# Four-block network with expert routing, gated delta recurrence and chosen-token attention

A Trainium2 kernel in Tile, and a series of changes to it. Each change is traced through the code, then its result is given.

The kernel runs its blocks one after another over 8 sequences of 512 tokens, passing activations through DRAM tiles such as `x1`, `x2` and `x3`. In `recurrence`, `solve(b)` forms the chunk matrices with `gram`, inverts their 32-wide diagonal blocks in `substitute` on VectorE, and joins the blocks with TensorE matmuls in `join`. `advance(b, t, x)` handles one of the four 128-token chunks of a sequence, carrying a state tile in `STATE["s"]`, and `finish` normalises, gates and projects each chunk into `x`. These are Python generators: the driver takes three steps of `solve(b + 1)` and one step of a pending `finish` at each yield of `advance`, which fixes only the order in which the code issues instructions. Tile derives the waits from tile accesses and gives slots in `pq` (4 PSUM buffers) and `un` (2 SBUF buffers by default) at first writes.

## The inputs

The reference program's inputs, by name, type and shape:

~~~text
L0_attn_x: float32 [8, 512, 256]
L0_attn_norm1_w: float32 [256]
L0_attn_norm2_w: float32 [256]
L0_attn_in_proj_w: float32 [1280, 256]
L0_attn_out_proj_w: float32 [256, 256]
L0_attn_fc_w: float32 [1024, 256]
L0_attn_proj_w: float32 [256, 1024]
L0_ffn_gate_w: float32 [8, 256]
L0_ffn_gate_b: float32 [8]
L0_ffn_w1: float32 [8, 256, 1024]
L0_ffn_b1: float32 [8, 1024]
L0_ffn_w3: float32 [8, 256, 1024]
L0_ffn_b3: float32 [8, 1024]
L0_ffn_w2: float32 [8, 512, 256]
L0_ffn_b2: float32 [8, 256]
L0_ffn_sw1: float32 [256, 1024]
L0_ffn_sb1: float32 [1024]
L0_ffn_sw3: float32 [256, 1024]
L0_ffn_sb3: float32 [1024]
L0_ffn_sw2: float32 [512, 256]
L0_ffn_sb2: float32 [256]
L1_attn_Wq: float32 [256, 1024]
L1_attn_Wk: float32 [256, 1024]
L1_attn_Wv: float32 [256, 512]
L1_attn_Wa: float32 [256, 8]
L1_attn_Wb: float32 [256, 8]
L1_attn_Wg: float32 [256, 512]
L1_attn_Wo: float32 [512, 256]
L1_attn_A_log: float32 [8]
L1_attn_dt_bias: float32 [8]
L1_attn_conv_q: float32 [1024, 4]
L1_attn_conv_k: float32 [1024, 4]
L1_attn_conv_v: float32 [512, 4]
L1_attn_o_norm_w: float32 [64]
L1_ffn_Wg: float32 [256, 1]
L1_ffn_Wq: float32 [256, 256]
L1_ffn_Wk: float32 [256, 256]
L1_ffn_Wv: float32 [256, 256]
L1_ffn_Wo: float32 [256, 256]
~~~

## The kernel

This version passes the check below. Parts that the changes do not touch are left out, as marked.

~~~python
import math
from contextlib import ExitStack
import numpy as np
import concourse.bacc as bacc
import concourse.bass as bass
import concourse.tile as tile
from concourse import mybir
from concourse.bass_utils import run_bass_kernel_spmd
from concourse._compat import with_exitstack
from concourse.masks import make_identity
F32 = mybir.dt.float32
R32 = mybir.dt.float32r
U32 = mybir.dt.uint32
I32 = mybir.dt.int32
AF = mybir.ActivationFunctionType
ALU = mybir.AluOpType
AX = mybir.AxisListType
PSUM = bass.MemoryType.PSUM
DRAM = bass.MemoryType.DRAM
P = 128
B, T, D = 8, 512, 256
NT = T // P
DK = D // P
RES = 1.0 / math.sqrt(2.0)
E, I2 = 8, 1024
ALPHA, LIMIT = 1.702, 7.0
SLOTS = 256
# ... lines 28 to 30 left out
CAP = B * T + SLOTS
TILES = (2 * B * T - E) // SLOTS + E
WCOLS = 2 * DK * I2 + I2 // 2 // P * D
def bc(ap, axis, n):
    ap = ap.unsqueeze(axis)
    shape = list(ap.shape)
    shape[axis] = n
    return ap.to_broadcast(shape)
class Pair:
    def __init__(self, pool, shape, name, **kw):
        tag = kw.pop("tag", name)
        self.hi = pool.tile(shape, R32, name=f"{name}_hi", tag=f"{tag}_hi", **kw)
        self.lo = pool.tile(shape, R32, name=f"{name}_lo", tag=f"{tag}_lo", **kw)
    def __getitem__(self, key):
        p = object.__new__(Pair)
        p.hi, p.lo = self.hi[key], self.lo[key]
        return p
@with_exitstack
def block(ctx: ExitStack, tc: tile.TileContext, a: dict, out: bass.AP, parts="ABCD"):
    nc = tc.nc
    V, S, G, TE = nc.vector, nc.scalar, nc.gpsimd, nc.tensor
    const = ctx.enter_context(tc.tile_pool(name="const", bufs=1))
    def cst(shape, name):
        return const.tile(shape, F32, name=name, tag=name)
# ... lines 55 to 64 left out
    def affine(ap, pattern, base, cm, op=ALU.is_ge, fill=0.0):
        G.affine_select(out=ap, in_=ap, pattern=pattern, compare_op=op, fill=fill, base=base, channel_multiplier=cm)
    def f32(ap):
        return ap.bitcast(F32)
    def products(ps, terms):
        n = 3 * len(terms)
        i = 0
        for l, r in terms:
            for x, y in ((l.hi, r.hi), (l.hi, r.lo), (l.lo, r.hi)):
                TE.matmul(ps, x, y, start=i == 0, stop=i == n - 1)
                i += 1
    def moments(pool, x, n):
        st = pool.tile([P, NT, 6], F32, name=f"st{n}", tag="st")
        mv = pool.tile([P, NT, 2], F32, name=f"mv{n}", tag="mv")
        for t in range(NT):
            V.bn_stats(st[:, t, :], x[:, t, :])
            V.bn_aggr(mv[:, t, :], st[:, t, :])
        return mv
    def seq(ap):
        return ap.rearrange("(t p) d -> p t d", p=P)
    def rows(ap):
        return ap.rearrange("(c p) f -> p c f", p=P)
    dram = ctx.enter_context(tc.tile_pool(name="dram", bufs=1, space=DRAM))
    x1 = [dram.tile([T, D], F32, name=f"x1_{b}") for b in range(B)]
    zs = [dram.tile([SLOTS, D], F32, name=f"zs{n}") for n in range(B * T // SLOTS)]
    ys = [dram.tile([SLOTS, D], F32, name=f"ys{n}") for n in range(B * T // SLOTS)]
    slots = dram.tile([E * CAP, D], F32, name="slots")
    ye = dram.tile([TILES * SLOTS, D], F32, name="ye")
    def first_block():
        with ExitStack() as cx:
            wp = cx.enter_context(tc.tile_pool(name="a_w", bufs=1))
# ... lines 96 to 99 left out
            nw = wp.tile([P, 2, DK], F32, name="nw")
            nc.scalar.dma_start(nw, a["norm_w"])
            with tc.tile_pool(name="a_raw", bufs=3) as rp:
                def prepare(dst, src, norm):
                    raw = rp.tile([P, DK, D], F32, name="raw", tag="raw")
                    nc.sync.dma_start(raw, src)
                    if norm is not None:
                        for c in range(DK):
                            S.activation(raw[:, c, :], raw[:, c, :], AF.Copy, scale=nw[:, norm, c : c + 1])
                    V.tensor_copy(dst.hi, raw)
                    G.tensor_sub(dst.lo, raw, f32(dst.hi))
# ... lines 111 to 117 left out
            heads = wp.tile([P, P], F32, name="heads")
# ... lines 119 to 122 left out
            first = [wp.tile([P, T], F32, name=f"first{n}") for n in range(2)]
            for f in first:
                G.memset(f, 0.0)
            sm = cx.enter_context(tc.tile_pool(name="a_sm", bufs=3))
            tk = cx.enter_context(tc.tile_pool(name="a_tk", bufs=2))
            ch = cx.enter_context(tc.tile_pool(name="a_ch", bufs=2))
            big = cx.enter_context(tc.tile_pool(name="a_big", bufs=1))
            pm = cx.enter_context(tc.tile_pool(name="a_pm", bufs=6, space=PSUM))
            po = cx.enter_context(tc.tile_pool(name="a_po", bufs=2, space=PSUM))
            def turn(src, n):
                dst = Pair(tk, [P, DK, T], f"hT{n}", tag="hT")
                for c in range(DK):
                    pt = pm.tile([P, T], F32, name=f"pt{n}_{c}", tag="pm")
                    for t in range(NT):
                        TE.transpose(pt[:, t * P : (t + 1) * P], src[:, t, c * P : (c + 1) * P], ident)
                    S.copy(dst.hi[:, c], pt)
                    V.tensor_sub(dst.lo[:, c], pt, f32(dst.hi[:, c]))
                return dst
            X, Z, H, Y = {}, {}, {}, {}
            def start(b):
                X[b] = x = tk.tile([P, NT, D], F32, name=f"x{b}", tag="x", bufs=3)
                nc.sync.dma_start(x, seq(a["x"][b]))
                mv = moments(sm, x, f"a{b}")
                rs = sm.tile([P, 2, NT], F32, name=f"rs{b}", tag="rs")
# ... lines 147 to 150 left out
                Z[b] = z = tk.tile([P, NT, D], F32, name=f"z{b}", tag="z")
                h = tk.tile([P, NT, D], F32, name=f"h{b}", tag="h")
# ... lines 153 to 156 left out
            def mix(b):
                hT = turn(H.pop(b), f"a{b}")
                Y[b] = y = Pair(ch, [P, DK, T], f"y{b}", tag="y")
                for c in range(DK):
                    def project(which):
                        ps = pm.tile([P, T], F32, name=f"pp{b}_{c}_{which}", tag="pm")
                        products(ps, [(win[:, which, k, c * P : (c + 1) * P], hT[:, k]) for k in range(DK)])
                        return ps
                    def chan(tag):
                        return ch.tile([P, T], F32, name=f"{tag}{b}_{c}", tag=tag)
# ... lines 167 to 182 left out
                    ms = pm.tile([P, T], F32, name=f"ms{b}_{c}", tag="pm")
# ... lines 184 to 202 left out
            def join(b):
                z, y = Z[b], Y.pop(b)
                for t in range(NT):
                    ps = po.tile([P, D], F32, name=f"po{b}_{t}", tag="po")
                    products(ps, [(y[:, k, t * P : (t + 1) * P], wout[:, k]) for k in range(DK)])
                    V.scalar_tensor_tensor(z[:, t, :], ps, RES, z[:, t, :], ALU.mult, ALU.add)
                h = tk.tile([P, NT, D], F32, name=f"h2{b}", tag="h")
                ss = sm.tile([P, NT], F32, name=f"ss{b}", tag="ss")
# ... lines 211 to 218 left out
            def feed(b):
# ... lines 220 to 222 left out
                for f in range(8):
                    ps = pm.tile([P, T], F32, name=f"pf{b}_{f}", tag="pm")
                    n, m = f // 2, f % 2 * P
                    products(ps, [(fc[:, n, k, m : m + P], hT[:, k]) for k in range(DK)])
                    s = ch.tile([P, T], F32, name=f"s{b}_{f}", tag="s")
# ... lines 228 to 230 left out
                for t in range(NT):
                    ps = po.tile([P, D], F32, name=f"pq{b}_{t}", tag="po")
# ... lines 233 to 264 left out
    def scatter(index, src):
        i = G.indirect_dma_start(slots, bass.IndirectOffsetOnAxis(ap=index, axis=0), src, None).ins
        tc.declare_no_dep(i, group="slots", reason="no slot is written twice")
        tc.add_to_no_dep_group("slots", i)
    def route(b, x, sm, tk, pm):
        nc.sync.dma_start(seq(x1[b]), x)
        mv = moments(sm, x, f"b{b}")
        rs = sm.tile([P, NT], F32, name=f"brs{b}", tag="brs")
        S.activation(rs, mv[:, :, 1], AF.Sqrt, bias=eps5)
        V.reciprocal(rs, rs)
        z = tk.tile([P, NT, D], F32, name=f"bz{b}", tag="z")
# ... lines 276 to 280 left out
        zT = tk.tile([P, DK, T], F32, name=f"bzT{b}", tag="zT", bufs=1)
        for c in range(DK):
            pt = pm.tile([P, T], F32, name=f"pbz{b}_{c}", tag="pm")
# ... lines 284 to 286 left out
        pl = pm.tile([P, P], F32, name=f"pl{b}", tag="pm")
# ... lines 288 to 290 left out
        lg = sm.tile([P, P], F32, name=f"lg{b}", tag="lg")
        S.copy(lg, pl)
        pl = pm.tile([P, NT, 32], F32, name=f"plt{b}", tag="pm")
        TE.transpose(pl, lg, ident)
        def s3(tag, n=NT):
            return sm.tile([P, n, E], F32, name=f"{tag}{b}", tag=tag)
        sc, bi, pick, s = s3("sc"), s3("bi"), s3("pick"), s3("s")
        top = sm.tile([P, NT], F32, name=f"top{b}", tag="top")
# ... lines 299 to 322 left out
        ps = pm.tile([P, NT + 1, E], F32, name=f"psl{b}", tag="pm")
# ... lines 324 to 328 left out
        for n in range(2):
            V.tensor_mul(pick, s, hot[n][:, b])
            V.tensor_reduce(slot[n][:, b], pick, AX.X, ALU.add)
            index = sm.tile([P, NT], U32, name=f"index{b}_{n}", tag=f"index{n}")
# ... lines 333 to 335 left out
    def place(sm):
        last = free[B % 2]
        zero = sm.tile([P, D], F32, name="zero", tag="zero")
        V.memset(zero, 0.0)
        pad = sm.tile([P, 2, E], F32, name="pad", tag="pad")
        G.iota(pad, [[P, 2], [0, E]], base=0, channel_multiplier=1, allow_small_or_imprecise_dtypes=True)
        V.tensor_add(pad, pad, bc(last, 1, 2))
        padi = sm.tile([P, 2, E], U32, name="padi", tag="padi")
# ... lines 344 to 348 left out
        count = sm.tile([P, E], F32, name="count", tag="count")
        V.tensor_sub(count, last, first_slot)
        step = sm.tile([P, E, n], F32, name="step", tag="step")
# ... lines 352 to 354 left out
        upto = sm.tile([P, E], F32, name="upto", tag="upto")
        V.tensor_tensor_scan(upto, count, count, 0.0, ALU.add, ALU.bypass)
        shift = sm.tile([P, E], F32, name="shift", tag="shift")
        V.tensor_sub(shift, upto, count)
        V.scalar_tensor_tensor(shift, shift, float(SLOTS), first_slot, ALU.mult, ALU.subtract)
        pick = sm.tile([P, B * NT, E], F32, name="pick2", tag="pick2")
        add = sm.tile([P, B * NT], F32, name="add", tag="add")
        row = []
        for c in range(2):
# ... lines 364 to 367 left out
            r = const.tile([P, B * NT], U32, name=f"row{c}", tag=f"row{c}")
            V.tensor_copy(r, add)
            row.append(r)
        num = sm.tile([1, TILES, E], F32, name="num", tag="num")
        G.iota(num, [[1, TILES], [0, E]], base=0, channel_multiplier=0, allow_small_or_imprecise_dtypes=True)
        done = sm.tile([1, TILES, E], F32, name="done", tag="done")
        V.tensor_tensor(done, num, bc(upto[0:1], 1, TILES), ALU.is_ge)
        which = sm.tile([1, 3, TILES], F32, name="which", tag="which")
# ... lines 376 to 384 left out
        table = const.tile([1, 2, TILES], I32, name="table")
        V.tensor_copy(table, which[:, 0:2])
        return row, table
    def experts(row, table):
        with ExitStack() as cx:
            wp = cx.enter_context(tc.tile_pool(name="b_w", bufs=1))
            ring = cx.enter_context(tc.tile_pool(name="b_ring", bufs=2))
            tk = cx.enter_context(tc.tile_pool(name="b_tk", bufs=2))
            p1 = cx.enter_context(tc.tile_pool(name="b_p1", bufs=3, space=PSUM))
            po = cx.enter_context(tc.tile_pool(name="b_po", bufs=2, space=PSUM))
            M = SLOTS // P
            NF = I2 // 2 // P
            PIECE = WCOLS // 5
            class Weights:
                def __init__(self, pool, nm, src, b2, bufs=1):
                    self.cols = pool.tile([P, 16], F32, name=f"cols{nm}", tag="cols", bufs=bufs)
                    nc.sync.dma_start(self.cols, src[:, WCOLS:])
                    self.b2 = pool.tile([P, D], F32, name=f"b2{nm}", tag="b2", bufs=bufs)
                    nc.sync.dma_start(self.b2, b2)
                    self.parts = []
                    for n in range(5):
                        raw = ring.tile([P, PIECE], F32, name=f"raw{nm}_{n}", tag="raw", bufs=5)
# ... lines 407 to 411 left out
                def inner(self, m, k, f):
                    return self.parts[2 * m + k][:, f * P : (f + 1) * P]
                def outer(self, f):
                    return self.parts[4][:, f * D : (f + 1) * D]
            def tokens(nm, src):
                x = tk.tile([P, M, D], F32, name=f"x{nm}", tag="x", bufs=3)
                nc.sync.dma_start(x, seq(src))
                xT = Pair(tk, [P, DK, SLOTS], f"xT{nm}", tag="xT")
                pt = po.tile([P, DK, SLOTS], F32, name=f"pt{nm}", tag="po")
                for c in range(DK):
                    for t in range(M):
                        TE.transpose(pt[:, c, t * P : (t + 1) * P], x[:, t, c * P : (c + 1) * P], ident)
                S.copy(xT.hi, pt)
                V.tensor_sub(xT.lo, pt, f32(xT.hi))
                return xT
            def inner(nm, w, xT):
                h = Pair(tk, [P, NF, SLOTS], f"h{nm}", tag="h")
                for f in range(0, NF, 2):
                    t1 = {}
                    for g in range(2):
                        ps = [p1.tile([P, 2, SLOTS], F32, name=f"p{nm}_{f}_{g}_{m}", tag=f"p{m}") for m in range(2)]
                        t1[g] = tk.tile([P, 2, SLOTS], F32, name=f"t1{nm}_{f}_{g}", tag=f"t1_{g}")
                        t3 = tk.tile([P, 2, SLOTS], F32, name=f"t3{nm}_{f}_{g}", tag="t3")
# ... lines 435 to 448 left out
            def outer(nm, w, h, dst):
                y = tk.tile([P, M, D], F32, name=f"y{nm}", tag="y")
                ps = po.tile([P, M, D], F32, name=f"py{nm}", tag="po")
                for t in range(M):
                    products(ps[:, t], [(h[:, f, t * P : (t + 1) * P], w.outer(f)) for f in range(NF)])
                V.scalar_tensor_tensor(y, ps, 1.0 / ALPHA, bc(w.b2, 1, M), ALU.mult, ALU.add)
                nc.scalar.dma_start(seq(dst), y)
            shared = Weights(wp, "s", a["expert"][E], a["b2"][E].partition_broadcast(P))
            before = 8
            def units():
                for n in range(before):
                    yield "s", n
                for n in range(TILES):
                    yield "e", n
                for n in range(before, B * T // SLOTS):
                    yield "s", n
# ... lines 465 to 481 left out
    def combine(b, row, tk):
        x = tk.tile([P, NT, D], F32, name=f"x{b}", tag="x")
        nc.sync.dma_start(x, seq(x1[b]))
        y = tk.tile([P, NT, D], F32, name=f"ysh{b}", tag="ysh")
# ... lines 486 to 489 left out
        for t in range(NT):
            for n in range(2):
                g = tk.tile([P, D], F32, name=f"got{b}_{t}_{n}", tag="got", bufs=8)
# ... lines 493 to 496 left out
    kTs = [dram.tile([P, H1, T], F32, name=f"kT{b}") for b in range(B)]
    qTs = [dram.tile([P, H1, T], F32, name=f"qT{b}") for b in range(B)]
    vTs = [dram.tile([P, H1 // 2, T], F32, name=f"vT{b}") for b in range(B)]
    gates = [dram.tile([NT, P, H1 * VD], F32, name=f"gates{b}") for b in range(B)]
    alphas = [dram.tile([NT, H1, P], F32, name=f"alphas{b}") for b in range(B)]
    x2 = [dram.tile([T, D], F32, name=f"x2_{b}") for b in range(B)]
    x3 = [dram.tile([T, D], F32, name=f"x3_{b}") for b in range(B)]
# ... lines 504 to 514 left out
    def projections(row):
        with ExitStack() as cx:
            wp = cx.enter_context(tc.tile_pool(name="c_w", bufs=1))
# ... lines 518 to 522 left out
            with tc.tile_pool(name="c_raw", bufs=2) as rp:
                for dst, n in ((wk, "gWk"), (wv, "gWv"), (wq, "gWq"), (wg, "gWg"), (wab, "gWab")):
                    for c in range(DK):
                        raw = rp.tile([P, dst.hi.shape[-1]], F32, name=f"raw{n}{c}", tag="raw")
# ... lines 527 to 529 left out
            conv = wp.tile([P, 20, 4], F32, name="conv")
            nc.scalar.dma_start(conv, a["gconv"])
            dtb = wp.tile([P, H1], F32, name="dtb")
            nc.scalar.dma_start(dtb, a["gdt_bias"].partition_broadcast(P))
            na = wp.tile([P, H1], F32, name="na")
# ... lines 535 to 537 left out
            onw = wp.tile([P, VD], F32, name="onw")
            nc.scalar.dma_start(onw, a["go_norm_w"].partition_broadcast(P))
            pick = wp.tile([P, 4, 32], F32, name="pick")
# ... lines 541 to 543 left out
            sm = cx.enter_context(tc.tile_pool(name="c_sm", bufs=2))
            tk = cx.enter_context(tc.tile_pool(name="c_tk", bufs=2))
            ch = cx.enter_context(tc.tile_pool(name="c_ch", bufs=3))
            pm = cx.enter_context(tc.tile_pool(name="c_pm", bufs=6, space=PSUM))
            po = cx.enter_context(tc.tile_pool(name="c_po", bufs=2, space=PSUM))
            def decays(b, xT):
                def s3(tag):
                    return sm.tile([P, NT, H1], F32, name=f"{tag}{b}", tag=tag)
                ps = po.tile([32, T], F32, name=f"pab{b}", tag="po")
                products(ps, [(wab[:, k], xT[:, k]) for k in range(DK)])
                ab = sm.tile([32, T], F32, name=f"ab{b}", tag="ab")
                S.copy(ab, ps)
                pab = po.tile([P, NT, 32], F32, name=f"pabt{b}", tag="po")
# ... lines 557 to 577 left out
                ps = po.tile([P, 3, NT, H1], F32, name=f"pdec{b}", tag="po")
# ... lines 579 to 582 left out
                pt = po.tile([NT * H1, P], F32, name=f"pal{b}", tag="po")
                TE.transpose(pt, u, ident)
                al = sm.tile([NT * H1, P], F32, name=f"al{b}", tag="al")
# ... lines 586 to 589 left out
            for b in range(B):
# ... lines 591 to 593 left out
                rs = sm.tile([P, NT], F32, name=f"crs{b}", tag="crs")
                S.activation(rs, mv[:, :, 1], AF.Sqrt, bias=eps5)
                V.reciprocal(rs, rs)
                z = tk.tile([P, NT, D], F32, name=f"cz{b}", tag="z")
# ... lines 598 to 600 left out
                for c in range(DK):
                    pt = pm.tile([P, T], F32, name=f"cpt{b}_{c}", tag="pm")
# ... lines 603 to 607 left out
                ss = po.tile([P, T], F32, name=f"pss{b}", tag="po")
                def channels(dst, w, m, at, norm):
                    for n in range(m):
                        ps = pm.tile([P, T], F32, name=f"pc{b}_{at}_{n}", tag="pm")
                        products(ps, [(w[:, k, n * P : (n + 1) * P], xT[:, k]) for k in range(DK)])
                        y, y2 = (ch.tile([P, T], F32, name=f"c{v}{b}_{at}_{n}", tag=f"c{v}") for v in ("y", "y2"))
# ... lines 614 to 619 left out
                        o = ch.tile([P, T], F32, name=f"co{b}_{at}_{n}", tag="co", bufs=4)
                        S.activation(o, y, AF.Silu)
                        nc.sync.dma_start(dst[b][:, n, :], o)
                        if norm is not None:
                            sq = ch.tile([P, T], F32, name=f"sq{b}_{at}_{n}", tag="sq", bufs=5)
# ... lines 625 to 634 left out
                for t in range(NT):
                    ps = pm.tile([P, H1, VD], F32, name=f"pg{b}_{t}", tag="pm")
                    products(ps, [(xT[:, k, t * P : (t + 1) * P], wg[:, k]) for k in range(DK)])
                    gate = ch.tile([P, H1, VD], F32, name=f"gate{b}_{t}", tag="gate")
# ... lines 639 to 641 left out
                s_ = ch.tile([P, T], F32, name=f"ssc{b}", tag="ssc", bufs=1)
                S.copy(s_, ss)
                pt = pm.tile([P, NT, 4, 32], F32, name=f"psst{b}", tag="pm")
                for t in range(NT):
                    TE.transpose(pt[:, t], s_[:, t * P : (t + 1) * P], ident)
                n2 = sm.tile([P, NT, 4, 4], F32, name=f"n2_{b}", tag="n2")
# ... lines 648 to 656 left out
    def recurrence():
        with ExitStack() as cx:
            wp = cx.enter_context(tc.tile_pool(name="r_w", bufs=1))
            wo = Pair(wp, [P, H1 * VD // P, D], "gwo")
            with tc.tile_pool(name="r_raw", bufs=2) as rp:
                raw = rp.tile([P, H1 * VD // P, D], F32, name="rawo")
# ... lines 663 to 665 left out
            blocks = dram.tile([2, NT, H1, 4, 32, 32], F32, name="blocks")
            turned = dram.tile([2, NT, H1, 4, 32, 32], F32, name="turned")
            ups = [wp.tile([P, NT, H1, P], F32, name=f"up{n}") for n in range(2)]
            lo = wp.tile([P, NT, H1, 64], F32, name="lo")
            for u in (*ups, lo):
                G.memset(u, 0.0)
            unit = wp.tile([P, 32, 32], F32, name="unit")
            G.memset(unit, 0.0)
            G.memset(unit.rearrange("p i j -> p (i j)")[:, ::33], 1.0)
            ld = cx.enter_context(tc.tile_pool(name="r_ld", bufs=2))
            at = cx.enter_context(tc.tile_pool(name="r_at", bufs=1))
            un = cx.enter_context(tc.tile_pool(name="r_un", bufs=2))
            sm = cx.enter_context(tc.tile_pool(name="r_sm", bufs=2))
            pa = cx.enter_context(tc.tile_pool(name="r_pa", bufs=2, space=PSUM))
            pq = cx.enter_context(tc.tile_pool(name="r_pq", bufs=4, space=PSUM))
            def decayed(b, t, what):
                al = ld.tile([P, H1 * P], F32, name=f"al{what}{b}_{t}", tag="al")
                nc.sync.dma_start(al, alphas[b][t].rearrange("h p -> (h p)").partition_broadcast(P))
                e = un.tile([P, H1, P], F32, name=f"e{what}{b}_{t}", tag="e")
                first = un.tile([P, H1, P], F32, name=f"first{what}{b}_{t}", tag="first", bufs=1)
                G.tensor_mul(first, bc(ident, 1, H1), bc(bk[b][:, t, :], 2, P))
                V.tensor_tensor_scan(e.rearrange("p h t -> p (h t)"), al, first.rearrange("p h t -> p (h t)"), 0.0, ALU.mult, ALU.add)
                return e
            def load(b, t, src, tag, n=H1):
                k = ld.tile([P, n, P], F32, name=f"{tag}{b}_{t}", tag=tag)
                nc.sync.dma_start(k, src[b][:, :, t * P : (t + 1) * P])
                return k
            def gram(b):
                ring = b % 2
                ATs[b] = []
                for t in range(NT):
# ... lines 697 to 699 left out
                    pk = pa.tile([P, H1, P], F32, name=f"pk{b}_{t}", tag="pa")
                    for h in range(H1):
                        TE.matmul(pk[:, h, :], kT[:, h, :], kT[:, h, :], start=True, stop=True)
                    yield
                    AT = at.tile([P, H1, P], F32, name=f"AT{b}_{t}", tag=f"AT{t}")
                    V.tensor_mul(AT, pk, e)
                    ATs[b].append(AT)
                    for n in range(4):
                        s = slice(32 * n, 32 * n + 32)
                        nc.scalar.dma_start(blocks[ring, t, :, n].rearrange("h i c -> i h c"), AT[s, :, s])
                    yield
            def substitute(b):
                up, ring = ups[b % 2], b % 2
                A = at.tile([P, 32, 32], F32, name=f"A{b}", tag="A")
                nc.scalar.dma_start(A, blocks[ring].rearrange("t h n i c -> (t h n) i c"))
                W = at.tile([P, 32, 32], F32, name=f"W{b}", tag="W")
                tmp = at.tile([P, 32, 32], F32, name=f"tmp{b}", tag="tmp")
                G.tensor_copy(W, unit)
                yield
                for i in range(31):
                    n, m = i + 1, 31 - i
                    V.tensor_mul(tmp[:, :n, :m], bc(A[:, i, i + 1 :], 1, n), bc(W[:, :n, i], 2, m))
                    V.tensor_sub(W[:, :n, i + 1 :], W[:, :n, i + 1 :], tmp[:, :n, :m])
                    yield
                nc.scalar.dma_start(turned[ring].rearrange("t h n i c -> (t h n) i c"), W)
                for n in range(4):
                    s = slice(32 * n, 32 * n + 32)
                    for t in range(NT):
                        nc.scalar.dma_start(up[s, t, :, s], turned[ring, t, :, n].rearrange("h i c -> i h c"))
                yield
                for n, c in ((0, 0), (1, 32), (2, 0)):
                    s = slice(32 * n, 32 * n + 32)
                    V.transpose(lo[s, :, :, c : c + 32].rearrange("p t h c -> p (t h) c"), up[s, :, :, s].rearrange("p t h c -> p (t h) c"))
                    yield
            def join(b, t):
                up, AT = ups[b % 2], ATs[b][t]
                m1 = un.tile([P, H1, 64], F32, name=f"m1_{b}_{t}", tag="m1")
                pm = pq.tile([P, H1, 32], F32, name=f"pm{b}_{t}", tag="pq")
                for h in range(H1):
                    for j in range(0, P, 64):
                        TE.matmul(pm[j + 32 : j + 64, h, :], AT[j : j + 32, h, j + 32 : j + 64], lo[j : j + 32, t, h, 0:32], start=True, stop=True, tile_position=(j, j + 32))
                for j in range(0, P, 64):
                    S.copy(m1[j + 32 : j + 64, :, 0:32], pm[j + 32 : j + 64])
                yield
                pl = pq.tile([P, H1, 32], F32, name=f"pl{b}_{t}", tag="pq")
# ... lines 745 to 747 left out
                pu = pq.tile([P, H1, 32], F32, name=f"pu{b}_{t}", tag="pq")
# ... lines 749 to 754 left out
                pm = pq.tile([P, H1, 64], F32, name=f"pmm{b}_{t}", tag="pq")
                for h in range(H1):
                    TE.matmul(pm[64:, h, :], AT[0:64, h, 64:], lo[0:64, t, h, :], start=True, stop=True, tile_position=(0, 64))
                m2 = un.tile([P, H1, 64], F32, name=f"m2_{b}_{t}", tag="m2")
                S.copy(m2[64:], pm[64:])
                yield
                pu = pq.tile([P, H1, 64], F32, name=f"puu{b}_{t}", tag="pq")
# ... lines 762 to 765 left out
            def solve(b):
                yield from gram(b)
                yield from substitute(b)
                for t in range(NT):
                    yield from join(b, t)
            def by_head(dst, src, scale):
                for h in range(H1):
                    S.activation(dst[:, h, :], src[:, h, :], AF.Copy, scale=scale[:, h : h + 1])
            STATE = {}
            def advance(b, t, x):
# ... lines 776 to 778 left out
                gate = ld.tile([P, H1, VD], F32, name=f"rgate{b}_{t}", tag="rgate")
                nc.sync.dma_start(gate, gates[b][t])
                def sv(tag, **kw):
                    return un.tile([P, H1, VD], F32, name=f"{tag}{b}_{t}", tag=tag, **kw)
                def pv(what):
                    return pq.tile([P, H1, VD], F32, name=f"{what}{b}_{t}", tag="pq")
# ... lines 785 to 799 left out
                pk = pa.tile([P, H1, P], F32, name=f"pqk{b}_{t}", tag="pa")
                for h in range(H1):
                    TE.matmul(pk[:, h, :], kT[:, h, :], qT[:, h, :], start=True, stop=True)
                QK = un.tile([P, H1, P], F32, name=f"QK{b}_{t}", tag="QK")
                V.tensor_mul(QK, pk, e)
                yield
                ps = pv("pw")
                for h in range(H1):
                    TE.matmul(ps[:, h, :], up[:, t, h, :], r[:, h, :], start=True, stop=True)
                w = sv("w")
                S.copy(w, ps)
                if t < NT - 1:
                    wd = sv("wd")
                    V.tensor_mul(wd, ps, bc(kd[b][:, t, :], 2, VD))
                yield
                if t < NT - 1:
                    pt = pa.tile([P, H1, P], F32, name=f"ptk{b}_{t}", tag="pa")
                    for h in range(H1):
                        TE.transpose(pt[:, h, :], kT[:, h, :], ident)
                    K = un.tile([P, H1, P], F32, name=f"K{b}_{t}", tag="K")
                    S.copy(K, pt)
                yield
                if state is not None:
                    ps = pv("pqs")
                    for h in range(H1):
                        TE.matmul(ps[:, h, :], qT[:, h, :], state[:, h, :], start=True, stop=True)
                    V.tensor_mul(o, ps, gam)
                yield
                if t < NT - 1:
                    ps = pv("pst")
                    for h in range(H1):
                        TE.matmul(ps[:, h, :], K[:, h, :], wd[:, h, :], start=True, stop=True)
                    STATE["s"] = new = sv("state")
                    if state is None:
                        V.tensor_copy(new, ps)
                    else:
                        G.tensor_mul(new, state, bc(dec[b][:, 2, t, :], 2, VD))
                        V.tensor_add(new, new, ps)
                yield
                ps = pv("pow")
                for h in range(H1):
                    TE.matmul(ps[:, h, :], QK[:, h, :], w[:, h, :], start=True, stop=True)
                if state is None:
                    V.tensor_copy(o, ps)
                else:
                    V.tensor_add(o, o, ps)
                out_.append(finish(b, t, o, gate, x))
                yield
            def finish(b, t, o, gate, x):
                G.tensor_mul(gate, o, gate)
                oq = un.tile([P, H1, VD], F32, name=f"oq{b}_{t}", tag="oq", bufs=1)
                S.activation(oq, o, AF.Square)
                ms = sm.tile([P, H1], F32, name=f"oms{b}_{t}", tag="oms")
                V.tensor_reduce(ms, oq, AX.X, ALU.add)
                V.tensor_mul(ms, ms, qn[b][:, t, :])
                V.tensor_mul(ms, ms, qn[b][:, t, :])
                S.activation(ms, ms, AF.Sqrt, bias=eps5, scale=1.0 / VD)
                V.reciprocal(ms, ms)
                V.tensor_mul(ms, ms, qn[b][:, t, :])
                yield
                by_head(gate, gate, ms)
                yield
                pt = pq.tile([P, H1 // 2, P], F32, name=f"pto{b}_{t}", tag="pq")
                for c in range(H1 // 2):
                    TE.transpose(pt[:, c, :], gate[:, 2 * c : 2 * c + 2, :], ident)
                oT = Pair(un, [P, H1 // 2, P], f"oT{b}_{t}", tag="oT", bufs=1)
                S.copy(oT.hi, pt)
                V.tensor_sub(oT.lo, pt, f32(oT.hi))
                yield
                ps = pq.tile([P, D], F32, name=f"py{b}_{t}", tag="pq")
                products(ps, [(oT[:, c], wo[:, c]) for c in range(H1 // 2)])
                V.tensor_add(x[:, t, :], ps, x[:, t, :])
                if t == NT - 1:
                    nc.sync.dma_start(seq(x3[b]), x)
                yield
            ATs, out_ = {}, []
            def step(g):
                try:
                    next(g)
                    return True
                except StopIteration:
                    return False
            for _ in solve(0):
                pass
            for b in range(B):
                x = ld.tile([P, NT, D], F32, name=f"rx{b}", tag="rx")
                nc.sync.dma_start(x, seq(x2[b]))
                ahead = solve(b + 1) if b < B - 1 else iter(())
                for t in range(NT):
                    for _ in advance(b, t, x):
                        for _ in range(3):
                            step(ahead)
                        if out_ and not step(out_[0]):
                            out_.pop(0)
                for _ in ahead:
                    pass
            for g in out_:
                for _ in g:
                    pass
    def chosen_attention(load_x):
        with ExitStack() as cx:
            wp = cx.enter_context(tc.tile_pool(name="d_w", bufs=1))
            wq, wk, wv, wo = (Pair(wp, [P, DK, D], f"m{n}") for n in ("wq", "wk", "wv", "wo"))
            with tc.tile_pool(name="d_raw", bufs=2) as rp:
                for dst, n in ((wq, "mWq"), (wk, "mWk"), (wv, "mWv"), (wo, "mWo")):
                    raw = rp.tile([P, DK, D], F32, name=f"raw{n}", tag="raw")
# ... lines 906 to 908 left out
            gate_row = wp.tile([P, D], F32, name="gate_row")
            nc.scalar.dma_start(gate_row, a["mWg"].partition_broadcast(P))
            unity = wp.tile([P, P], R32, name="unity")
            V.tensor_copy(unity, ones)
            qs = [wp.tile([P, H2, C1], R32, name=f"qs{n}") for n in range(2)]
            ks = [wp.tile([P, H2, C1], R32, name=f"ks{n}") for n in range(2)]
# ... lines 915 to 919 left out
            vs = [wp.tile([P, 2, H2, 32], F32, name=f"vs{n}") for n in range(2)]
# ... lines 921 to 923 left out
            zero = wp.tile([1, D], F32, name="zero_row")
            G.memset(zero, 0.0)
            sorted_ = [dram.tile([T, D], F32, name=f"sorted{b}") for b in range(B)]
            attended = [dram.tile([C1 + 1, D], F32, name=f"attended{b}") for b in range(B)]
            parts_ = [dram.tile([2, 2, H2, HD, C1], F32, name=f"parts{n}") for n in range(2)]
            maxima = [dram.tile([2, H2, C1], F32, name=f"maxima{n}") for n in range(2)]
            for t in attended:
                nc.scalar.dma_start(t[C1 : C1 + 1, :], zero)
            sm = cx.enter_context(tc.tile_pool(name="d_sm", bufs=3))
            tk = cx.enter_context(tc.tile_pool(name="d_tk", bufs=2))
            pp = cx.enter_context(tc.tile_pool(name="d_pp", bufs=2, space=PSUM))
            px = cx.enter_context(tc.tile_pool(name="d_px", bufs=4, space=PSUM))
            pv = cx.enter_context(tc.tile_pool(name="d_pv", bufs=1, space=PSUM))
            NS = C1 // P
            X, GATE, ROW = {}, {}, {}
            def choose(b):
                X[b] = x = tk.tile([P, NT, D], F32, name=f"dx{b}", tag="x", bufs=4)
                load_x(b, x)
                mv = moments(sm, x, f"d{b}")
                rs = sm.tile([P, NT], F32, name=f"drs{b}", tag="drs")
                S.activation(rs, mv[:, :, 1], AF.Sqrt, bias=eps5)
                V.reciprocal(rs, rs)
                z = tk.tile([P, NT, D], F32, name=f"dz{b}", tag="z")
                tmp = tk.tile([P, NT, D], F32, name=f"dtmp{b}", tag="tmp", bufs=1)
                GATE[b] = gate = sm.tile([P, NT], F32, name=f"gate{b}", tag="gate", bufs=4)
# ... lines 949 to 954 left out
                hi = sm.tile([P, NT], R32, name=f"gate_hi{b}", tag="gate_hi")
                V.tensor_copy(hi, gate)
                lo = sm.tile([P, NT], F32, name=f"gate_lo{b}", tag="gate_lo")
                V.tensor_sub(lo, gate, f32(hi))
                dg = [tk.tile([P, NT, P], R32, name=f"dg{b}_{n}", tag=f"dg{n}", bufs=1) for n in range(2)]
# ... lines 960 to 962 left out
                ps = pp.tile([P, T], F32, name=f"pgt{b}", tag="pp")
                for n in range(2):
                    TE.matmul(ps, unity, dg[n], start=n == 0, stop=n == 1)
                row = tk.tile([P, T], F32, name=f"row{b}", tag="row")
                S.copy(row, ps)
                rank = sm.tile([P, NT, 3], F32, name=f"rank{b}", tag="rank")
                V.memset(rank, 0.0)
                c = tk.tile([P, T], F32, name=f"cmp{b}", tag="cmp", bufs=1)
# ... lines 971 to 979 left out
                r = sm.tile([P, NT], F32, name=f"ranks{b}", tag="ranks")
                V.tensor_reduce(r, rank, AX.X, ALU.add)
                place_ = sm.tile([P, NT], U32, name=f"place{b}", tag="place")
# ... lines 983 to 988 left out
                ROW[b] = back_ = sm.tile([P, NT], U32, name=f"back{b}", tag="back", bufs=4)
                V.tensor_copy(back_, r)
            def project(b):
                z = tk.tile([P, NS, D], F32, name=f"cz{b}", tag="cz")
                nc.sync.dma_start(z, seq(sorted_[b][0:C1, :]))
                cT = Pair(tk, [P, DK, C1], f"cT{b}", tag="cT")
                pt = pp.tile([P, DK, C1], F32, name=f"pcz{b}", tag="pp")
# ... lines 996 to 1000 left out
                for n, (w, scale) in enumerate(((wq, 0.25), (wk, 1.0))):
                    ps = pp.tile([P, 2, C1], F32, name=f"pqk{b}_{n}", tag="pp")
# ... lines 1003 to 1012 left out
                ps = pp.tile([P, NS, D], F32, name=f"pv{b}", tag="pp")
# ... lines 1014 to 1016 left out
            def attend(b):
                q, k, v = qs[b % 2], ks[b % 2], vs[b % 2]
                mx = sm.tile([P, NS, H2], F32, name=f"mx{b}", tag="mx")
                for s in range(NS):
                    for h in range(0, H2, 2):
                        ps = px.tile([P, 2, C1], F32, name=f"ps{b}_{s}_{h}", tag="px")
# ... lines 1023 to 1025 left out
                pt = pp.tile([H2, NS, P], F32, name=f"pmx{b}", tag="pp")
# ... lines 1027 to 1034 left out
                oT = tk.tile([P, 4, C1], F32, name=f"oT{b}", tag="oT")
                for g in range(0, 4, 2):
                    po = pv.tile([P, 2, C1], F32, name=f"po{b}_{g}", tag="pv", bufs=2)
                    for gg in range(2):
                        for s in range(NS):
                            es = []
                            for j in range(0, 4, 2):
                                h = 4 * (g + gg) + j
                                ps = px.tile([P, 2, C1], F32, name=f"pst{b}_{h}_{s}", tag="px")
                                for i in range(2):
                                    TE.matmul(ps[:, i], k[:, h + i, s * P : (s + 1) * P], q[:, h + i], start=True, stop=True)
                                e = tk.tile([P, 2, C1], F32, name=f"e{b}_{h}_{s}", tag="e", bufs=4)
# ... lines 1047 to 1052 left out
                o = tk.tile([P, NS, H2, HD], F32, name=f"do{b}", tag="o", bufs=1)
                den = sm.tile([P, NS, H2], F32, name=f"den{b}", tag="den")
                for s in range(NS):
                    pt = pp.tile([P, H2, 32], F32, name=f"pto{b}_{s}", tag="pp")
# ... lines 1057 to 1060 left out
                pt = pp.tile([P, DK, C1], F32, name=f"pto{b}", tag="pp")
# ... lines 1062 to 1067 left out
                ps = pp.tile([P, NS, D], F32, name=f"pwo{b}", tag="pp")
                for s in range(NS):
                    products(ps[:, s], [(aT[:, c, s * P : (s + 1) * P], wo[:, c]) for c in range(DK)])
                y = tk.tile([P, NS, D], F32, name=f"dy{b}", tag="y")
                S.copy(y, ps)
                nc.sync.dma_start(seq(attended[b][0:C1, :]), y)
            def finish(b):
                x, gate, back_ = X.pop(b), GATE.pop(b), ROW.pop(b)
                for t in range(NT):
                    g = tk.tile([P, D], F32, name=f"dgot{b}_{t}", tag="got", bufs=4)
                    G.indirect_dma_start(g, None, attended[b], bass.IndirectOffsetOnAxis(ap=back_[:, t : t + 1], axis=0))
                    V.scalar_tensor_tensor(x[:, t, :], g, gate[:, t : t + 1], x[:, t, :], ALU.mult, ALU.add)
                nc.sync.dma_start(seq(out[b]), x)
            earlier = wp.tile([P, P], F32, name="earlier")
# ... lines 1082 to 1094 left out
    elif "B" in parts:
        with ExitStack() as cx:
            sm = cx.enter_context(tc.tile_pool(name="a_sm", bufs=3))
            tk = cx.enter_context(tc.tile_pool(name="a_tk", bufs=2))
            pm = cx.enter_context(tc.tile_pool(name="a_pm", bufs=6, space=PSUM))
            for b in range(B):
                x = tk.tile([P, NT, D], F32, name=f"x{b}", tag="x", bufs=3)
# ... lines 1102 to 1104 left out
    if "B" in parts:
        with tc.tile_pool(name="a_place", bufs=1) as sm:
            row, table = place(sm)
        with tc.manual_schedule(engines={mybir.EngineType.SP}):
            experts(row, table)
    if parts[-1] == "A" or parts[-1] == "B":
        with tc.tile_pool(name="c_x", bufs=2) as tk:
# ... lines 1112 to 1115 left out
    if "C" in parts:
        if "B" not in parts:
            def combine(b, row, tk):
                x = tk.tile([P, NT, D], F32, name=f"x{b}", tag="x")
                nc.sync.dma_start(x, seq(a["x"][b]))
                return x
        projections(row)
        recurrence()
    if "D" in parts:
        chosen_attention(lambda b, x: nc.sync.dma_start(x, seq(x3[b] if "C" in parts else a["x"][b])))
    else:
        with tc.tile_pool(name="c_x", bufs=2) as tk:
            for b in range(B):
                x = tk.tile([P, NT, D], F32, name=f"x{b}", tag="x")
# ... lines 1130 to 1133 left out
    def cols(v):
        return v.reshape(-1, P).T
    def split(w):
        return np.concatenate([w[..., ::2], w[..., 1::2]], -1)
    def chunks(w):
        return w.reshape(-1, P, w.shape[-1]).transpose(1, 0, 2).reshape(P, -1)
    def expert(w1, b1, w3, b3, w2):
        return np.concatenate([chunks(split(w1)), chunks(split(w3)), chunks(w2), cols(split(b1)), cols(split(b3))], 1)
# ... lines 1142 to 1158 left out
def kernel(**i):
    arrays = layout(i)
    nc = bacc.Bacc("TRN2", target_bir_lowering=False, num_devices=1)
    aps = {k[3:]: nc.dram_tensor(k, v.shape, mybir.dt.from_np(v.dtype), kind="ExternalInput").ap() for k, v in arrays.items()}
    out = nc.dram_tensor("out_x", (B, T, D), F32, kind="ExternalOutput").ap()
    with tile.TileContext(nc) as tc:
        block(tc, aps, out)
    r = run_bass_kernel_spmd(nc, [arrays], core_ids=[0])
    return r.results[0]["out_x"]
~~~

## The check

Each version is built for the chip and then run in the instruction-level simulator with its race detector on. The run must end, and the outputs must be finite and agree with the reference within bounds. A version can fail by a data race (a PSUM bank conflict among them), a semaphore race, a deadlock, NaN or inf, wrong values, a read of memory that it has not written, or a refusal by the build. The simulator fills memory that was never written with NaN and refuses most reads of bytes that still belong to an earlier tile. Tile gives a tile its slot at its first write; tiles of one tag take their slots in the order in which the code first writes them, while other ready work may be reordered; a deadlock over slots is found when the kernel is built.

## Change 1, to the kernel above

~~~diff
--- before.py
+++ after.py
@@ -715,12 +715,10 @@
                 W = at.tile([P, 32, 32], F32, name=f"W{b}", tag="W")
                 tmp = at.tile([P, 32, 32], F32, name=f"tmp{b}", tag="tmp")
                 G.tensor_copy(W, unit)
-                yield
                 for i in range(31):
                     n, m = i + 1, 31 - i
                     V.tensor_mul(tmp[:, :n, :m], bc(A[:, i, i + 1 :], 1, n), bc(W[:, :n, i], 2, m))
                     V.tensor_sub(W[:, :n, i + 1 :], W[:, :n, i + 1 :], tmp[:, :n, :m])
-                    yield
                 nc.scalar.dma_start(turned[ring].rearrange("t h n i c -> (t h n) i c"), W)
                 for n in range(4):
                     s = slice(32 * n, 32 * n + 32)
~~~

The change removes the two yields around and inside the 31-step loop of `substitute`, so one step of `solve` issues the whole substitution. Two things are to be checked: whether each update of `W` and `tmp` is ordered by its data rather than by the yields, and whether the `pq` and `un` tiles of `join` still get slots where they now fall among the pieces of `advance`.

Step `i` writes `tmp[:, :n, :m]` with `V.tensor_mul`, reading column `i` of `W`, and then `V.tensor_sub` rewrites `W[:, :n, i + 1 :]`. From `i` = 1 on, column `i` above its diagonal was last written by the subtraction of step `i - 1`, which also was the last reader of `tmp`. All 62 instructions sit on VectorE in code order. The Trainium skill's page "VectorE: DVE Perf Modes" says that this order alone does not make such a read safe. Tile takes the waits from the accesses to `W` and `tmp`, and a Python yield is no access. `G.tensor_copy(W, unit)` and the DMA into `turned[ring]` are tied through `W` as well.

With 32 stops gone, the pieces of `join` come 32 steps earlier. `pq` has 4 slots, and the printed pieces fill and read out a tile before they yield: `pm` into `m1`, `pmm` into `m2`, then `pw`, `pqs`, `pst`, `pow`, `pto`, `py`. Among these, a fifth tile waits only for readers already issued; `pl`, `pu` and `puu` are read in lines left out, which the change does not touch. `m1` and `m2` have their own tags with 2 slots each, and `for _ in ahead: pass` still ends one solve before the next starts.

Verdict: it passes the check.

Result: the version passed the check.

## Change 2, on top of change 1

~~~diff
--- before.py
+++ after.py
@@ -715,10 +715,12 @@
                 W = at.tile([P, 32, 32], F32, name=f"W{b}", tag="W")
                 tmp = at.tile([P, 32, 32], F32, name=f"tmp{b}", tag="tmp")
                 G.tensor_copy(W, unit)
+                yield
                 for i in range(31):
                     n, m = i + 1, 31 - i
                     V.tensor_mul(tmp[:, :n, :m], bc(A[:, i, i + 1 :], 1, n), bc(W[:, :n, i], 2, m))
                     V.tensor_sub(W[:, :n, i + 1 :], W[:, :n, i + 1 :], tmp[:, :n, :m])
+                    yield
                 nc.scalar.dma_start(turned[ring].rearrange("t h n i c -> (t h n) i c"), W)
                 for n in range(4):
                     s = slice(32 * n, 32 * n + 32)
@@ -841,11 +843,7 @@
                     V.tensor_copy(o, ps)
                 else:
                     V.tensor_add(o, o, ps)
-                out_.append(finish(b, t, o, gate, x))
-                yield
-            def finish(b, t, o, gate, x):
-                G.tensor_mul(gate, o, gate)
-                oq = un.tile([P, H1, VD], F32, name=f"oq{b}_{t}", tag="oq", bufs=1)
+                oq = sv("oq", bufs=1)
                 S.activation(oq, o, AF.Square)
                 ms = sm.tile([P, H1], F32, name=f"oms{b}_{t}", tag="oms")
                 V.tensor_reduce(ms, oq, AX.X, ALU.add)
@@ -854,12 +852,11 @@
                 S.activation(ms, ms, AF.Sqrt, bias=eps5, scale=1.0 / VD)
                 V.reciprocal(ms, ms)
                 V.tensor_mul(ms, ms, qn[b][:, t, :])
-                yield
-                by_head(gate, gate, ms)
-                yield
+                V.tensor_mul(o, o, bc(ms, 2, VD))
+                G.tensor_mul(o, o, gate)
                 pt = pq.tile([P, H1 // 2, P], F32, name=f"pto{b}_{t}", tag="pq")
                 for c in range(H1 // 2):
-                    TE.transpose(pt[:, c, :], gate[:, 2 * c : 2 * c + 2, :], ident)
+                    TE.transpose(pt[:, c, :], o[:, 2 * c : 2 * c + 2, :], ident)
                 oT = Pair(un, [P, H1 // 2, P], f"oT{b}_{t}", tag="oT", bufs=1)
                 S.copy(oT.hi, pt)
                 V.tensor_sub(oT.lo, pt, f32(oT.hi))
~~~

The change restores the yields in `substitute`, moves the body of `finish` into `advance`, and scales `o` in place by `ms` and `gate` before the transposes. Two things are to be checked: whether the `AF.Square` into `oq` reads `o` before it is rescaled, and whether the output projection and `x3` store run for every `t` while `out_` stays empty.

`S.activation(oq, o, AF.Square)` is followed by `V.tensor_reduce(ms, oq, AX.X, ALU.add)`, the chain through `Sqrt` and `V.reciprocal`, and then `V.tensor_mul(o, o, bc(ms, 2, VD))`. The rescale takes `ms`, `ms` comes from `oq`, and `oq` comes from the unscaled `o`, so the data itself puts the square first. `G.tensor_mul(o, o, gate)` reads the rescaled `o`, and the transposes read its result. `gate` is no longer multiplied by `o` beforehand, so the product is `o`, `ms` and `gate`, each once, the same three factors as in the version it starts from.

The lines after `oT` now belong to `advance`: `products`, `V.tensor_add(x[:, t, :], ps, x[:, t, :])` and, under `t == NT - 1`, the store to `x3[b]`. `for _ in advance(b, t, x)` runs each generator to its end, giving 4 projections and one store per sequence, 32 and 8 in all. An empty `out_` short-circuits the test in the driver. `oT` has 1 slot and lives across one yield; `products` reads it before the next chunk writes its own.

Verdict: it passes the check.

Result: the version passed the check.

## Change 3, on top of change 1

~~~diff
--- before.py
+++ after.py
@@ -715,10 +715,12 @@
                 W = at.tile([P, 32, 32], F32, name=f"W{b}", tag="W")
                 tmp = at.tile([P, 32, 32], F32, name=f"tmp{b}", tag="tmp")
                 G.tensor_copy(W, unit)
+                yield
                 for i in range(31):
                     n, m = i + 1, 31 - i
                     V.tensor_mul(tmp[:, :n, :m], bc(A[:, i, i + 1 :], 1, n), bc(W[:, :n, i], 2, m))
                     V.tensor_sub(W[:, :n, i + 1 :], W[:, :n, i + 1 :], tmp[:, :n, :m])
+                    yield
                 nc.scalar.dma_start(turned[ring].rearrange("t h n i c -> (t h n) i c"), W)
                 for n in range(4):
                     s = slice(32 * n, 32 * n + 32)
@@ -816,14 +818,28 @@
                         TE.transpose(pt[:, h, :], kT[:, h, :], ident)
                     K = un.tile([P, H1, P], F32, name=f"K{b}_{t}", tag="K")
                     S.copy(K, pt)
-                yield
+                gam = bc(dec[b][:, 0, t, :], 2, VD)
+                o = sv("o")
                 if state is not None:
+                    ps = pv("pks")
+                    for h in range(H1):
+                        TE.matmul(ps[:, h, :], kT[:, h, :], state[:, h, :], start=True, stop=True)
+                    ks = sv("ks", bufs=1)
+                    V.tensor_mul(ks, ps, gam)
+                    G.tensor_sub(r, r, ks)
                     ps = pv("pqs")
                     for h in range(H1):
                         TE.matmul(ps[:, h, :], qT[:, h, :], state[:, h, :], start=True, stop=True)
                     V.tensor_mul(o, ps, gam)
-                yield
+                ps = pv("pw")
+                for h in range(H1):
+                    TE.matmul(ps[:, h, :], up[:, t, h, :], r[:, h, :], start=True, stop=True)
+                w = sv("w")
+                S.copy(w, ps)
+                new = None
                 if t < NT - 1:
+                    wd = sv("wd")
+                    V.tensor_mul(wd, ps, bc(kd[b][:, t, :], 2, VD))
                     ps = pv("pst")
                     for h in range(H1):
                         TE.matmul(ps[:, h, :], K[:, h, :], wd[:, h, :], start=True, stop=True)
~~~

The change restores the yields in `substitute` and replaces two yields in `advance` with code that allocates `o`, subtracts `ks` from `r`, and computes `pw`, `w` and `wd`. Two things are to be checked: whether `r`, as the last `pw` matmuls read it, has the `ks` term subtracted exactly once, and whether the tiles `o`, `ks`, `w` and `wd` find free slots in code order.

The first `pw` matmuls read `r` ahead of the new code, and in the version it starts from the `w` and `wd` made there go straight into `pow` and `pst`. That `r` is therefore already the complete right-hand side for the chunk. The new lines compute `ks` from `kT`, `state` and `gam`, and `G.tensor_sub(r, r, ks)` changes the same tile in place. Tile orders this write after the first `pw` reads and before the second ones, so the second `pw` is `up` times `r - ks`.

`w` and `wd` are rebound to that product, so `pow` falls short by `QK` applied to `up` times `ks`, and `pst` carries the error into `STATE["s"]`. States are stored for `t` = 0, 1 and 2, so chunks 1 to 3 take the surplus subtraction and the error compounds.

Slots are no obstacle. `pks`, `pqs`, `pw` and `pst` are each read out before the next `pq` tile's first write; `ks` is released by `G.tensor_sub`, and `o` by the two reads in the first step of `finish`; the first `w` and `wd` have no reader left, and each of these tags but `ks` has 2 slots. The program ends with finite, wrong values.

Verdict: it gives wrong values.

Result: the version gave wrong values.

~~~text
output 0 (8, 512, 256): relative error 5.538e-01 (under 2e-2 is asked for); farthest at (2, 468, 76): 159.51116943359375 for -153.2039337158203
~~~
